# Attention phase: second batch's query transposes interleaved with the attention units, PSUM bank plan for transposes and head outputs, and softmax on negated scores

A Trainium2 kernel in raw Bass, reviewed for correctness before it was run.

## The reference

~~~python
import numpy as np
import jax
import jax.numpy as jnp
def _softmax(x, axis=-1):
    return jax.nn.softmax(x, axis=axis)
def _gelu(x):
    return jax.nn.gelu(x, approximate=True)
def _silu(x):
    return jax.nn.silu(x)
def _sigmoid(x):
    return jax.nn.sigmoid(x)
def _layernorm(x, axis=-1, eps=1e-05):
    m = jnp.mean(x, axis=axis, keepdims=True)
    v = jnp.var(x, axis=axis, keepdims=True)
    return (x - m) / jnp.sqrt(v + eps)
def _scatter_add(tgt, idx, src, axis=0):
    return tgt.at[idx].add(src)
def _segment_sum(src, seg, n):
    return jax.ops.segment_sum(src, seg, n)
kernel_name = 'mk_perceiver_d1_seqx_r2_b5b8dc'
def setup_inputs(seed: int=0):
    np.random.seed(seed)
    _w = jnp.asarray
    def _rec_inputs():
        import jax
        import jax.numpy as jnp
        _rk = jax.random.key(seed)
        x = -0.000125 + 0.9999 * jax.random.normal(jax.random.fold_in(_rk, 1), (2, 128, 2048), jnp.float32)
        _lenS = 128 - jax.random.randint(jax.random.fold_in(_rk, 7), (2,), 0, max(1, 128 // 4) + 1, jnp.int32)
        _lenS2 = 2048 - jax.random.randint(jax.random.fold_in(_rk, 8), (2,), 0, max(1, 2048 // 4) + 1, jnp.int32)
        _ctx_4096P = jax.random.normal(jax.random.fold_in(_rk, 11), (2, 16, 2048), jnp.float32)
        _ctx_4096c = jax.random.dirichlet(jax.random.fold_in(_rk, 511), 0.3 * jnp.ones((16,), jnp.float32), (2, 2048))
        _ctx_4096t = jnp.einsum('bsk,bkd->bsd', _ctx_4096c, _ctx_4096P)
        _ctx_4096t = _ctx_4096t * jax.lax.rsqrt(jnp.mean(jnp.square(_ctx_4096t)) + 1e-12) * 0.953939
        ctx_4096 = -5.72187e-05 + 0.999849 * (_ctx_4096t + 0.3 * jax.random.normal(jax.random.fold_in(_rk, 611), (2, 2048, 2048), jnp.float32))
        return (x, ctx_4096)
    x, ctx_4096 = _rec_inputs()
    def _L0_xattn_setup():
        import jax, jax.numpy as jnp
        import numpy as np
        QMIN = 0.0
        QMAX = 255.0
        def fake_quant(x, scale, zp):
            s = scale.reshape(())
            z = zp.reshape(())
            q = jnp.clip(jnp.round(x / s + z), QMIN, QMAX)
            return (q - z) * s
        key = jax.random.key(seed)
        k1, k2 = jax.random.split(key)
        B, M, K, N = (4, 1024, 2048, 2048)
        x1 = jax.random.normal(k1, (B, M, K), dtype=jnp.float32)
        x2 = jax.random.normal(k2, (B, K, N), dtype=jnp.float32)
        x1_scale = jnp.full((1,), 8.0 / 255.0, dtype=jnp.float32)
        x1_zp = jnp.full((1,), 128.0, dtype=jnp.float32)
        x2_scale = jnp.full((1,), 8.0 / 255.0, dtype=jnp.float32)
        x2_zp = jnp.full((1,), 128.0, dtype=jnp.float32)
        return {'x1': x1, 'x2': x2, 'x1_scale': x1_scale, 'x1_zp': x1_zp, 'x2_scale': x2_scale, 'x2_zp': x2_zp}
    _L0_xattn_all = _L0_xattn_setup()
    _L0_xattn_in = {k: v for k, v in _L0_xattn_all.items() if k in ('x1_scale', 'x1_zp', 'x2_scale', 'x2_zp')}
    del _L0_xattn_all
    def _L0_attn_setup():
        import jax, jax.numpy as jnp
        import numpy as np
        HIDDEN = 2048
        NUM_HEADS = 32
        HEAD_DIM = HIDDEN // NUM_HEADS
        B, S = (2, 512)
        def _alibi_slopes(n):
            start = 2.0 ** (-2.0 ** (-(np.log2(n) - 3)))
            return np.array([start ** (i + 1) for i in range(n)], dtype=np.float32)
        key = jax.random.key(seed)
        k1, k2, k3, k4 = jax.random.split(key, 4)
        hidden_states = jax.random.normal(k1, (B, S, HIDDEN), jnp.float32)
        Wq = jax.random.normal(k2, (HIDDEN, HIDDEN), jnp.float32) * 0.02
        Wkv = jax.random.normal(k3, (HIDDEN, 2 * HEAD_DIM), jnp.float32) * 0.02
        Wo = jax.random.normal(k4, (HIDDEN, HIDDEN), jnp.float32) * 0.02
        return {'hidden_states': hidden_states, 'Wq': Wq, 'Wkv': Wkv, 'Wo': Wo}
    _L0_attn_all = _L0_attn_setup()
    _L0_attn_in = {k: v for k, v in _L0_attn_all.items() if k in ('Wq', 'Wkv', 'Wo')}
    del _L0_attn_all
    def _L0_ffn_setup():
        import jax, jax.numpy as jnp
        import numpy as np
        IN_FEATURES = 2048
        OUT_FEATURES = 2048
        WBITS = 4
        GROUPSIZE = 128
        PACK_FACTOR = 32 // WBITS
        MASK = (1 << WBITS) - 1
        def _unpack4(packed, axis_len):
            shifts = jnp.arange(PACK_FACTOR, dtype=jnp.int32) * WBITS
            nib = packed[..., :, None] >> shifts & MASK
            return nib.reshape(*packed.shape[:-1], axis_len)
        key = jax.random.key(seed)
        k1, k2, k3, k4, k5 = jax.random.split(key, 5)
        x = jax.random.normal(k1, (4, 1024, IN_FEATURES), dtype=jnp.float32)
        qweight = jax.random.randint(k2, (IN_FEATURES * WBITS // 32, OUT_FEATURES), jnp.iinfo(jnp.int32).min, jnp.iinfo(jnp.int32).max, dtype=jnp.int32)
        num_groups = IN_FEATURES // GROUPSIZE
        qzeros = jax.random.randint(k3, (num_groups, OUT_FEATURES * WBITS // 32), jnp.iinfo(jnp.int32).min, jnp.iinfo(jnp.int32).max, dtype=jnp.int32)
        scales = jax.random.uniform(k4, (num_groups, OUT_FEATURES), dtype=jnp.float32, minval=0.001, maxval=0.02)
        bias = jax.random.normal(k5, (OUT_FEATURES,), dtype=jnp.float32)
        return {'x': x, 'qweight': qweight, 'qzeros': qzeros, 'scales': scales, 'bias': bias}
    _L0_ffn_all = _L0_ffn_setup()
    _L0_ffn_in = {k: v for k, v in _L0_ffn_all.items() if k in ('qweight', 'qzeros', 'scales', 'bias')}
    del _L0_ffn_all
    return {'x': x, 'ctx_4096': ctx_4096, 'L0_xattn_x1_scale': _L0_xattn_in['x1_scale'], 'L0_xattn_x1_zp': _L0_xattn_in['x1_zp'], 'L0_xattn_x2_scale': _L0_xattn_in['x2_scale'], 'L0_xattn_x2_zp': _L0_xattn_in['x2_zp'], 'L0_attn_Wq': _L0_attn_in['Wq'], 'L0_attn_Wkv': _L0_attn_in['Wkv'], 'L0_attn_Wo': _L0_attn_in['Wo'], 'L0_ffn_qweight': _L0_ffn_in['qweight'], 'L0_ffn_qzeros': _L0_ffn_in['qzeros'], 'L0_ffn_scales': _L0_ffn_in['scales'], 'L0_ffn_bias': _L0_ffn_in['bias']}
def reference(x, ctx_4096, L0_xattn_x1_scale, L0_xattn_x1_zp, L0_xattn_x2_scale, L0_xattn_x2_zp, L0_attn_Wq, L0_attn_Wkv, L0_attn_Wo, L0_ffn_qweight, L0_ffn_qzeros, L0_ffn_scales, L0_ffn_bias):
    import jax
    import jax.numpy as jnp
    def _L0_xattn_ref(x1, x2, x1_scale, x1_zp, x2_scale, x2_zp):
        import jax, jax.numpy as jnp
        import numpy as np
        QMIN = 0.0
        QMAX = 255.0
        def fake_quant(x, scale, zp):
            s = scale.reshape(())
            z = zp.reshape(())
            q = jnp.clip(jnp.round(x / s + z), QMIN, QMAX)
            return (q - z) * s
        q1 = fake_quant(x1, x1_scale, x1_zp)
        q2 = fake_quant(x2, x2_scale, x2_zp)
        return jnp.matmul(q1, q2)
    def _L0_attn_ref(hidden_states, Wq, Wkv, Wo):
        import jax, jax.numpy as jnp
        import numpy as np
        HIDDEN = 2048
        NUM_HEADS = 32
        HEAD_DIM = HIDDEN // NUM_HEADS
        B, S = (2, 512)
        def _alibi_slopes(n):
            start = 2.0 ** (-2.0 ** (-(np.log2(n) - 3)))
            return np.array([start ** (i + 1) for i in range(n)], dtype=np.float32)
        b, s, h = hidden_states.shape
        scale = HEAD_DIM ** (-0.5)
        q = (hidden_states @ Wq).reshape(b, s, NUM_HEADS, HEAD_DIM)
        kv = hidden_states @ Wkv
        k, v = (kv[..., :HEAD_DIM], kv[..., HEAD_DIM:])
        scores = jnp.einsum('bqhd,bkd->bhqk', q, k) * scale
        pos = jnp.arange(s)
        slopes = jnp.asarray(_alibi_slopes(NUM_HEADS))
        bias = slopes[:, None, None] * (pos[None, None, :] - pos[None, :, None]).astype(jnp.float32)
        causal = pos[None, :] <= pos[:, None]
        scores = jnp.where(causal[None, None], scores + bias[None], -jnp.inf)
        attn = jax.nn.softmax(scores, axis=-1)
        out = jnp.einsum('bhqk,bkd->bqhd', attn, v).reshape(b, s, h)
        return out @ Wo
    def _L0_ffn_ref(x, qweight, qzeros, scales, bias):
        import jax, jax.numpy as jnp
        import numpy as np
        IN_FEATURES = 2048
        OUT_FEATURES = 2048
        WBITS = 4
        GROUPSIZE = 128
        PACK_FACTOR = 32 // WBITS
        MASK = (1 << WBITS) - 1
        def _unpack4(packed, axis_len):
            shifts = jnp.arange(PACK_FACTOR, dtype=jnp.int32) * WBITS
            nib = packed[..., :, None] >> shifts & MASK
            return nib.reshape(*packed.shape[:-1], axis_len)
        shifts = jnp.arange(PACK_FACTOR, dtype=jnp.int32) * WBITS
        wq = qweight[:, None, :] >> shifts[None, :, None] & MASK
        wq = wq.reshape(IN_FEATURES, OUT_FEATURES)
        zq = _unpack4(qzeros, OUT_FEATURES) + 1
        g_idx = jnp.arange(IN_FEATURES, dtype=jnp.int32) // GROUPSIZE
        W = scales[g_idx] * (wq - zq[g_idx]).astype(scales.dtype)
        return jnp.einsum('bsi,io->bso', x, W) + bias
    x = x + _L0_xattn_ref(_layernorm(x, axis=-1), ctx_4096, L0_xattn_x1_scale, L0_xattn_x1_zp, L0_xattn_x2_scale, L0_xattn_x2_zp)
    x = x + _L0_attn_ref(_layernorm(x, axis=-1), L0_attn_Wq, L0_attn_Wkv, L0_attn_Wo)
    x = x + _L0_ffn_ref(_layernorm(x, axis=-1), L0_ffn_qweight, L0_ffn_qzeros, L0_ffn_scales, L0_ffn_bias)
    return x
_drawn_inputs = setup_inputs
def setup_inputs(seed=0):
    import zlib
    import numpy as np
    out = dict(_drawn_inputs(seed))
    spreads = {}
    factors = {'L0_attn_Wq': 8.0, 'L0_attn_Wkv': 6.825, 'L0_attn_Wo': 6.852, 'L0_ffn_bias': 3.145}
    for name, (base, spread) in spreads.items():
        noise = np.random.default_rng([zlib.crc32(name.encode()), seed]).standard_normal(out[name].shape)
        drawn = base * np.exp(spread * noise) if base else spread * noise
        out[name] = jnp.asarray(drawn.astype(out[name].dtype))
    for name, factor in factors.items():
        out[name] = (out[name] * factor).astype(out[name].dtype)
    return out
~~~

## The kernel before

This version passed the check below.

Parts that the change does not touch are left out, as marked.

~~~python
import numpy as np
import concourse.bass as bass
from concourse import mybir
from contextlib import ExitStack
F32 = mybir.dt.float32
F32R = mybir.dt.float32r
BF16 = mybir.dt.bfloat16
U8 = mybir.dt.uint8
U16 = mybir.dt.uint16
I32 = mybir.dt.int32
ALU = mybir.AluOpType
ACT = mybir.ActivationFunctionType
AXX = mybir.AxisListType.X
P = 128
B = 2
D = 2048
KT = D // P
CH = 512
NCH = D // CH
HEADS = 32
DH = D // HEADS
GRP = 4
PAIRS = KT // GRP
UNITS = B * GRP
EPS = 1e-5
QSHIFT = 128.0
MASKED = -3.0e38
RAW = 2
SPLIT = 4
Q8 = 4
AHEAD = SPLIT
BITS = 4
GROUPSIZE = 128
QROWS = D * BITS // 32
HALVES = QROWS // P
PACK = 32 // BITS
PER_GROUP = GROUPSIZE // PACK
CTX_TILES = B * KT
GROUPS = D // GROUPSIZE
NPAIR = KT // 2
CBLK = 32
W_KV, W_Q, W_O, W_F, W_END = 0, 1, 1 + KT, 1 + 2 * KT, 1 + 3 * KT
POOL_UPPER = (W_O + 2, W_O + 3)
POOL_LOWER = (W_KV, W_O + 2, W_O + 3, W_F, W_F + 1, W_F + 2)
# ... lines 45 to 50 left out
def perceiver(nc, x, ctx_in, s1, z1, s2, z2, wq, wkv, wo, qweight, qzeros, scales, bias, out):
# ... lines 52 to 55 left out
    with ExitStack() as ec:
        def sb(name, shape, dt):
            return ec.enter_context(nc.sbuf_tensor(name, shape, dt))
        def sem(name):
            return ec.enter_context(nc.semaphore(name))
        resid = sb("resid", [P, B, D], F32)
        with nc.sbuf_tensor("qt_lo", [P, B, KT, P], F32R) as qt_lo:
            pass
        work = sb("work", [P, B, D], F32)
        xt_hi = sb("xt_hi", [P, KT, B * P], F32R)
        xt_lo = sb("xt_lo", [P, KT, B * P], F32R)
        raw = sb("raw", [P, RAW, D], F32)
        w_hi = sb("w_hi", [P, SPLIT, D], F32R)
        with nc.sbuf_tensor("ctx_raw", [P, Q8, D], F32) as ctx_raw:
# ... lines 70 to 72 left out
        with nc.sbuf_tensor("k_split", [P, 2, B, 2, P], F32R) as k_split:
            pass
        arena_end = sb("arena_end", [P, D], F32)
        alibi = sb("alibi", [P, GRP, 2 * PAIRS, P], F32)
        with nc.sbuf_tensor("early", [P, B, D], F32) as early:
            pass
        with nc.sbuf_tensor("qt_hi", [P, B, KT, P], F32R) as qt_hi:
# ... lines 80 to 83 left out
        k_t = sb("k_t", [P, B * P], F32)
        v_rows = sb("v_rows", [P, B, DH], F32)
        ident = sb("ident", [P, P], F32)
        ident16 = sb("ident16", [P, P], BF16)
        ones16 = sb("ones16", [P, P], BF16)
# ... lines 89 to 94 left out
        rowterm = sb("rowterm", [P, B], F32)
        sums = sb("sums", [P, B, NCH], F32)
        sq_sum = sb("sq_sum", [P, B], F32)
        neg_mean = sb("neg_mean", [P, B], F32)
        warm = sb("warm", [P, 1], F32)
        eps_col = sb("eps_col", [P, 1], F32)
        stats = sb("stats", [P, NCH, 6], F32)
        mv = sb("mv", [P, B, 2], F32)
        var = sb("var", [P, B], F32)
        sd = sb("sd", [P, B], F32)
        nt = sb("nt", [P, 4], F32)
        rstd = sb("rstd", [P, B], F32)
        mx = sb("mx", [P, 2, 8], F32)
        neg_mx = sb("neg_mx", [P, 2, 8], F32)
        den = sb("den", [P, 2, 8], F32)
        rden = sb("rden", [P, 2, 8], F32)
        group_of = sb("group_of", [P, HALVES, P], F32R)
        rsum = sb("rsum", [P, B * P], F32R)
        part_lo = sb("part_lo", [P, 2], F32)
        one_row = sb("one_row", [P, 1], F32)
        q8 = arena[:, 0:D].bitcast(U8).rearrange("p (s n) -> p s n", s=4)
        q16 = arena[:, D:2 * D].bitcast(BF16).rearrange("p (s n) -> p s n", s=2)
        at = arena_end[:].bitcast(BF16).rearrange("p (k m) -> p k m", k=KT)
        prob_slots = [arena[:, 0:D // 2], arena[:, D // 2:D], arena_end[:, D // 2:D]]
        prob_t = arena[:, D:2 * D].rearrange("p (s n) -> p s n", s=2)
# ... lines 120 to 127 left out
        rtmp = kv_t[:]
        scale = alibi[:].rearrange("p g h k -> p (g h k)").rearrange("p (h n) -> p h n", h=HALVES)
        alibi_flat = alibi[:].rearrange("p g h k -> p g (h k)")
        bank = ec.enter_context(nc.psum_tensor("bank", [P, 8, CH], F32))
        x_loaded = [sem(f"x_loaded{b}") for b in range(B)]
# ... lines 133 to 170 left out
        hi_out = sem("hi_out")
        lo_out = sem("lo_out")
        split_hi = sem("split_hi")
        split_lo = sem("split_lo")
# ... lines 175 to 180 left out
        v_out = sem("v_out")
        q_out = sem("q_out")
        qt_done = sem("qt_done")
        qt_hi_out = sem("qt_hi_out")
        qt_lo_out = sem("qt_lo_out")
        score_done = sem("score_done")
        score_out = sem("score_out")
        mx_set = sem("mx_set")
        exp_done = sem("exp_done")
        prob_set = sem("prob_set")
# ... lines 191 to 209 left out
        def raw_slot(w):
            return w % RAW
        def raw_arrivals(w):
            return 16 * ((w - W_Q) // RAW + 1)
        COLSUM_BANK = (4, 3)
        AT_BANK = 6
        def tr_bank(n, g):
            return g % 3 if n == 0 else 4 * (n % B) + g
        def nibble_slot(m):
            return work[:, 1, :] if m == 0 else raw[:, m % RAW, :]
        def nibble_values(m, e):
            return nibble_slot(m).bitcast(BF16).rearrange("p (n e) -> p n e", e=2)[:, :, e]
        def prob(u):
            return prob_slots[u % len(prob_slots)]
        def product_done(engine, stage, b):
            if b == 0:
                engine.wait_ge(gemm_done, stage + 1)
            else:
                engine.wait_ge(w_used, W_Q + KT * (stage + 1))
        def lower_part(engine, w):
            if w in POOL_LOWER:
                engine.wait_ge(pool_lo, POOL_LOWER.index(w) + 1)
            else:
                engine.wait_ge(split_lo, w + 1 - sum(v < w for v in POOL_LOWER))
        def upper_part(engine, w):
            engine.wait_ge(split_hi, w + 1 - sum(v < w for v in POOL_UPPER))
        @block.sync
        def _(sp):
# ... lines 238 to 248 left out
            sp.wait_ge(a8_set, 2)
            sp.dma_start(work[:, 1, :].rearrange("p (t n) -> p t n", t=KT), wkv_tile).then_inc(wkv_loaded, 16)
            ctx_groups(KT // Q8, CTX_TILES // Q8)
            for k in range(RAW):
# ... lines 253 to 264 left out
            for k in range(6):
                load_weight(wo_tiles, W_O, k)
            sp.wait_ge(lo_out, 4 * 2 * B)
            sp.wait_ge(corr_zero, 1)
            for blk in range(3):
# ... lines 270 to 287 left out
            for b in range(B):
                for n in range(NCH):
                    sp.wait_ge(final_set, NCH * b + n + 1)
                    sp.dma_start(out[b, :, n * CH:(n + 1) * CH], work[:, b, n * CH:(n + 1) * CH]).then_inc(stored, 16)
            sp.wait_ge(stored, 16 * B * NCH)
        @block.gpsimd
        def _(pool):
# ... lines 295 to 343 left out
            nc.gpsimd.tensor_tensor(w_lo[:, W_KV % SPLIT, :], work[:, 1, :],
                                    w_hi[:, W_KV % SPLIT, :].bitcast(F32), ALU.subtract).then_inc(pool_lo, 1)
            pool.wait_ge(ctx_mm, CTX_TILES)
            nc.gpsimd.memset(k_split[:].bitcast(F32), 0.0).then_inc(k_zero, 1)
            for w in POOL_UPPER:
# ... lines 349 to 352 left out
                nc.gpsimd.tensor_tensor(w_lo[:, w % SPLIT, :], raw[:, raw_slot(w), :],
                                        w_hi[:, w % SPLIT, :].bitcast(F32), ALU.subtract).then_inc(pool_lo, 1)
            pool.wait_ge(lo_out, 4 * 2 * B)
            link(nc.gpsimd.memset(zraw.bitcast(F32), 0.0))
            nc.gpsimd.memset(corr[:], 0.0).then_inc(corr_zero, 1)
            pool.wait_ge(scale_set, HALVES)
            for w in POOL_LOWER[-3:]:
# ... lines 360 to 362 left out
                nc.gpsimd.tensor_tensor(w_lo[:, w % SPLIT, :], nibble_values(m, e), scale[:, m // 4, :],
                                        ALU.mult).then_inc(pool_lo, 1)
        @block.scalar
        def _(act):
# ... lines 367 to 370 left out
            def squares_of(n):
# ... lines 372 to 377 left out
                nc.scalar.activation(sd[:, b:b + 1], sq_sum[:, b:b + 1], ACT.Sqrt, bias=eps_col[:],
                                     scale=1.0 / D).then_inc(sd_set, 1)
            def round_ctx(g, s):
                act.wait_ge(ctx_loaded[s], g * 16 + 16)
                nc.scalar.activation(q8[:, s], ctx_raw[:, s, :], ACT.Identity, bias=prm[:, 3:4],
                                     scale=inv[:, 2:3]).then_inc(ctx_q, 1)
            def quantise_rows(b):
                act.wait_ge(norm1, b + 1)
                nc.scalar.activation(a8[:, b * D:(b + 1) * D], work[:, b, :], ACT.Identity, bias=prm[:, 1:2],
                                     scale=inv[:, 0:1]).then_inc(a8_set, 1)
            def upper(n, g):
                b = n % B
                act.wait_ge(tr_done, 4 * (n if n < B else n - B) + g + 1)
                nc.scalar.activation(xt_hi[:, 4 * g:4 * g + 4, b * P:(b + 1) * P],
                                     bank[:, tr_bank(n, g), :].rearrange("p (t m) -> p t m", t=4),
                                     ACT.Copy).then_inc(hi_out, 1)
            def upper_w(w):
                if w == W_KV:
# ... lines 396 to 400 left out
                source = work[:, 1, :] if w == W_KV else raw[:, raw_slot(w), :]
                nc.scalar.activation(w_hi[:, w % SPLIT, :], source, ACT.Copy).then_inc(split_hi, 1)
            act.dma_start(resid[:, 0, :], x[0]).then_inc(x_loaded[0], 16)
            act.wait_ge(prm_set, 1)
# ... lines 405 to 436 left out
            for w in range(SPLIT, W_O):
                upper_w(w)
                if w == SPLIT + 1:
                    act.wait_ge(kv_out, 1)
                    for a in range(2):
                        act.dma_start(k_t[a * DH:(a + 1) * DH, :], kv_t[0:DH, :]).then_inc(k_dup, 16)
                if w == SPLIT + 4:
                    act.wait_ge(k_dup, 2 * 16)
                    act.wait_ge(k_zero, 1)
                    for a in range(2):
                        nc.scalar.activation(k_split[a * DH:(a + 1) * DH, 0, :, a, :],
                                             k_t[a * DH:(a + 1) * DH, :].rearrange("p (b k) -> p b k", b=B),
                                             ACT.Copy).then_inc(k_hi_set, 1)
            def q_rows(b):
                product_done(act, 0, b)
                for n in range(NCH):
                    nc.scalar.activation(work[:, b, n * CH:(n + 1) * CH], bank[:, 4 * b + n, :],
                                         ACT.Copy).then_inc(q_out, 1)
            def q_t_hi(b):
                for g in range(4):
                    act.wait_ge(qt_done, 4 * b + g + 1)
                    nc.scalar.activation(qt_hi[:, b, 4 * g:4 * g + 4, :],
                                         bank[:, 4 * b + g, :].rearrange("p (t m) -> p t m", t=4),
                                         ACT.Copy).then_inc(qt_hi_out, 1)
            q_rows(0)
            upper_w(W_O)
            q_t_hi(0)
            upper_w(W_O + 1)
            def exps(u):
                act.wait_ge(mx_set, u + 1)
                for h in range(2 * PAIRS):
                    c = slice(h * P, (h + 1) * P)
                    ins = nc.scalar.activation(prob(u)[:, c], prob(u)[:, c], ACT.Exp,
                                               bias=neg_mx[:, u % 2, h:h + 1], accum_out=den[:, u % 2, h:h + 1])
                    if h % PAIRS == PAIRS - 1:
                        ins.then_inc(exp_done, 1)
            def probs_t_out(u):
                act.wait_ge(pt_done, 2 * u + 1)
                if u >= 2:
                    act.wait_ge(av_done, u - 1)
                nc.scalar.activation(prob_t[:, u % 2, 0:CH], bank[:, 4, :], ACT.Copy).then_inc(pt_out_act, 1)
            def heads_hi(u):
                b, g = divmod(u, GRP)
                act.wait_ge(av_done, u + 1)
                nc.scalar.activation(xt_hi[:, 4 * g:4 * g + 4, b * P:(b + 1) * P],
                                     bank[:, 6 + u % 2, :].rearrange("p (t m) -> p t m", t=4),
                                     ACT.Copy).then_inc(hi_out, 1)
            exps(0)
            q_rows(1)
            exps(1)
            q_t_hi(1)
            probs_t_out(0)
            for u in range(2, UNITS):
                exps(u)
                probs_t_out(u - 1)
                heads_hi(u - 2)
            probs_t_out(UNITS - 1)
            heads_hi(UNITS - 2)
            heads_hi(UNITS - 1)
            nc.scalar.activation(warm[:], eps_col[:], ACT.Sqrt)
            for w in range(W_O + SPLIT, W_F - 1):
                upper_w(w)
            def less_eight(m):
                act.wait_ge(nib_set, m + 1)
                nc.scalar.activation(nibble_slot(m).bitcast(BF16), nibble_slot(m).bitcast(U16), ACT.Copy,
                                     bias=-8.0).then_inc(d8_set, 1)
            less_eight(0)
            upper_w(W_F - 1)
            act.wait_ge(bias_loaded, 16 * 2)
            nc.scalar.activation(corr_r[:], corr[:], ACT.Copy).then_inc(corr_hi, 1)
            less_eight(1)
            squares_of(4)
# ... lines 509 to 519 left out
        def _(dve):
# ... lines 521 to 525 left out
            def moments(b):
                for c in range(NCH):
                    ins = nc.vector.bn_stats(stats[:, c, :], resid[:, b, c * CH:(c + 1) * CH])
                link(ins)
                link(nc.vector.bn_aggr(mv[:, b, :], stats[:].rearrange("p c s -> p (c s)")))
                nc.vector.tensor_scalar(var[:, b:b + 1], mv[:, b, 1:2], EPS, None, ALU.add).then_inc(var_set, 1)
            def mean_of(n):
                b = n % B
                link(nc.vector.reduce_sum(mv[:, b, 0:1], sums[:, b, :], AXX))
                link(nc.vector.tensor_scalar(mv[:, b, 0:1], mv[:, b, 0:1], 1.0 / D, None, ALU.mult))
                nc.vector.tensor_scalar(neg_mean[:, b:b + 1], mv[:, b, 0:1], -1.0, None,
                                        ALU.mult).then_inc(mean_set, 1)
            def variance_of(n):
                b = n % B
                dve.wait_ge(sq_set, n - 2)
                link(nc.vector.tensor_scalar(var[:, b:b + 1], sq_sum[:, b:b + 1], 1.0 / D, EPS, ALU.mult, ALU.add))
            def reciprocal_sd(n):
                b = n % B
# ... lines 544 to 553 left out
            def remainder(n, g):
                b = n % B
                dve.wait_ge(hi_out, 4 * n + g + 1)
                nc.vector.tensor_tensor(xt_lo[:, 4 * g:4 * g + 4, b * P:(b + 1) * P],
                                        bank[:, tr_bank(n, g), :].rearrange("p (t m) -> p t m", t=4),
                                        xt_hi[:, 4 * g:4 * g + 4, b * P:(b + 1) * P].bitcast(F32),
                                        ALU.subtract).then_inc(lo_out, 1)
            def remainder_w(w):
                upper_part(dve, w)
                nc.vector.tensor_tensor(w_lo[:, w % SPLIT, :], raw[:, raw_slot(w), :],
                                        w_hi[:, w % SPLIT, :].bitcast(F32), ALU.subtract).then_inc(split_lo, 1)
            dve.wait_ge(prm_loaded, 64)
            link(nc.vector.reciprocal(inv[:], prm[:]))
            link(nc.vector.tensor_scalar(dif[:], prm[:], -1.0, QSHIFT, ALU.mult, ALU.add))
            link(nc.vector.tensor_tensor(ss[:], prm[:, 0:1], prm[:, 2:3], ALU.mult))
            nc.vector.tensor_scalar(kdd[:], dif[:, 1:2], dif[:, 3:4], float(D), ALU.mult, ALU.mult).then_inc(prm_set, 1)
            dve.wait_ge(prm_set, 1)
            nc.vector.memset(sel, 0.0).then_inc(sel_zero, 1)
# ... lines 572 to 597 left out
            def convert_ctx(s):
                nc.vector.tensor_scalar(q16[:, s % 2], q8[:, s], -QSHIFT, None, ALU.add).then_inc(ctx_c, 1)
            def colsums(b):
                dve.wait_ge(ctx_mm, KT * (b + 1))
                if b == 1:
                    dve.wait_ge(tr_done, 4)
                nc.vector.tensor_copy(work[:, 0, 0:CH], bank[:, COLSUM_BANK[b], :]).then_inc(colsum_out, 1)
            def first_residual(b):
                for n in range(NCH):
# ... lines 607 to 678 left out
            dve.wait_ge(vt_done, 1)
            nc.vector.tensor_copy(v_rows[:], bank[:, 7, B * P:B * P + B * DH].rearrange("p (b d) -> p b d", b=B)
                                  ).then_inc(v_out, 1)
            for w in range(SPLIT, W_O):
                remainder_w(w)
                if w == SPLIT + 4:
                    dve.wait_ge(k_hi_set, 2)
                    for a in range(2):
                        half = slice(a * DH, (a + 1) * DH)
                        nc.vector.tensor_tensor(k_split[half, 1, :, a, :],
                                                k_t[half, :].rearrange("p (b k) -> p b k", b=B),
                                                k_split[half, 0, :, a, :].bitcast(F32),
                                                ALU.subtract).then_inc(k_lo_set, 1)
            def q_t_lo(b):
                dve.wait_ge(qt_done, 4 * b + 4)
                for g in range(4):
                    dve.wait_ge(qt_hi_out, 4 * b + g + 1)
                    nc.vector.tensor_tensor(qt_lo[:, b, 4 * g:4 * g + 4, :],
                                            bank[:, 4 * b + g, :].rearrange("p (t m) -> p t m", t=4),
                                            qt_hi[:, b, 4 * g:4 * g + 4, :].bitcast(F32),
                                            ALU.subtract).then_inc(qt_lo_out, 1)
            def biased_scores(u):
                g = u % GRP
                dve.wait_ge(score_done, u + 1)
                if u >= 3:
                    dve.wait_ge(pt_done, 2 * (u - 2))
                for a in range(2):
                    ins = nc.vector.scalar_tensor_tensor(out=prob(u)[:, a * CH:(a + 1) * CH],
                                                         in0=bank[:, 2 * (u % 2) + a, :], scalar=DH ** -0.5,
                                                         in1=alibi_flat[:, g, a * CH:(a + 1) * CH], op0=ALU.mult, op1=ALU.add)
                ins.then_inc(score_out, 1)
            def maxima(u):
                dve.wait_ge(score_out, u + 1)
                link(nc.vector.reduce_max(mx[:, u % 2, :], prob(u).rearrange("p (h k) -> p h k", k=P), AXX))
                nc.vector.tensor_scalar(neg_mx[:, u % 2, :], mx[:, u % 2, :], -1.0, None, ALU.mult).then_inc(mx_set, 1)
            def over_sum(u):
                for a in range(2):
                    h = slice(a * PAIRS, (a + 1) * PAIRS)
                    dve.wait_ge(exp_done, 2 * u + a + 1)
                    link(nc.vector.reciprocal(rden[:, u % 2, h], den[:, u % 2, h]))
                    half = prob(u)[:, a * CH:(a + 1) * CH].rearrange("p (h k) -> p h k", k=P)
                    nc.vector.tensor_tensor(half, half, rden[:, u % 2, h].unsqueeze(2).to_broadcast([P, PAIRS, P]),
                                            ALU.mult).then_inc(prob_set, 1)
            def probs_t_out(u):
                dve.wait_ge(pt_done, 2 * u + 2)
                if u >= 2:
                    dve.wait_ge(av_done, u - 1)
                nc.vector.tensor_copy(prob_t[:, u % 2, CH:2 * CH], bank[:, 5, :]).then_inc(pt_out_dve, 1)
            def heads_lo(u):
                b, g = divmod(u, GRP)
                dve.wait_ge(hi_out, 4 * B + u + 1)
                nc.vector.tensor_tensor(xt_lo[:, 4 * g:4 * g + 4, b * P:(b + 1) * P],
                                        bank[:, 6 + u % 2, :].rearrange("p (t m) -> p t m", t=4),
                                        xt_hi[:, 4 * g:4 * g + 4, b * P:(b + 1) * P].bitcast(F32),
                                        ALU.subtract).then_inc(lo_out, 1)
            remainder_w(W_O)
            q_t_lo(0)
            remainder_w(W_O + 1)
            for u in range(2):
                biased_scores(u)
                maxima(u)
            over_sum(0)
            q_t_lo(1)
            for u in range(1, UNITS):
                if u + 1 < UNITS:
                    biased_scores(u + 1)
                    maxima(u + 1)
                probs_t_out(u - 1)
                over_sum(u)
                if u >= 2:
                    heads_lo(u - 2)
            probs_t_out(UNITS - 1)
            heads_lo(UNITS - 2)
            heads_lo(UNITS - 1)
            def nibbles(m):
                h, s = divmod(m, 4)
                dve.wait_ge(packed_loaded, 16 * (h + 1))
                if m >= 3:
                    lower_part(dve, W_F + 2 * (m - RAW))
                    lower_part(dve, W_F + 2 * (m - RAW) + 1)
                elif m >= 1:
                    lower_part(dve, W_F - 3 + m)
# ... lines 761 to 770 left out
            link(ins)
            link(nc.vector.tensor_scalar(corr_z[rows, :], zi, -1.0, 7.0, ALU.mult, ALU.add))
            remainder_w(W_O + 8)
            nc.vector.tensor_tensor(corr[rows, :], corr[rows, :], corr_z[rows, :], ALU.mult).then_inc(corr_set, 1)
            for h in range(HALVES):
                remainder_w(W_O + 9 + 2 * h)
                dve.wait_ge(scales_loaded, 16 * (GROUPS // HALVES) * (h + 1))
                link(nc.vector.tensor_copy(scale_hi[:, h], scale[:, h]))
                remainder_w(W_O + 10 + 2 * h)
                nc.vector.tensor_tensor(scale[:, h], scale[:, h], scale_hi[:, h], ALU.subtract).then_inc(scale_set, 1)
            remainder_w(W_O + 13)
            dve.wait_ge(scale_set, HALVES)
# ... lines 783 to 787 left out
            def ffn_upper(w):
# ... lines 789 to 791 left out
                nc.vector.tensor_tensor(w_hi[:, w % SPLIT, :], nibble_values(m, e), scale_hi[:, m // 4, :],
                                        ALU.mult).then_inc(split_hi, 1)
            def ffn_lower(w):
                m, e = divmod(w - W_F, 2)
                nc.vector.tensor_tensor(w_lo[:, w % SPLIT, :], nibble_values(m, e), scale[:, m // 4, :],
                                        ALU.mult).then_inc(split_lo, 1)
            def second_residual(b):
                product_done(dve, 1, b)
# ... lines 800 to 807 left out
            nc.vector.scalar_tensor_tensor(out=corr_r[:], in0=corr_r[:].bitcast(F32), scalar=part_lo[:, 0:1],
                                           in1=corr[:], op0=ALU.mult, op1=ALU.add).then_inc(corr_split, 1)
            second_residual(0)
            mean_of(4)
# ... lines 812 to 832 left out
            nc.vector.scalar_tensor_tensor(out=rsum[:], in0=rsum_t.bitcast(F32), scalar=part_lo[:, 1:2], in1=rtmp,
                                           op0=ALU.mult, op1=ALU.add).then_inc(rs_out, 1)
            for m in range(2, NPAIR):
                ffn_upper(W_F + 2 * m)
# ... lines 837 to 841 left out
            for b in range(B):
                for n in range(NCH):
                    c = slice(n * CH, (n + 1) * CH)
                    dve.wait_ge(ffn_done, NCH * b + n + 1)
                    nc.vector.tensor_tensor(work[:, b, c], bank[:, 4 * b + n, :], resid[:, b, c],
                                            ALU.add).then_inc(final_set, 1)
        @block.tensor
        def _(pe):
# ... lines 850 to 856 left out
            def ctx_tile(b, k, slot, start, stop):
# ... lines 858 to 862 left out
                for n in range(NCH):
                    r = P // NCH * n
                    ins = mm(bank[r:r + P // NCH, COLSUM_BANK[b], :], ones16[:, 0:P // NCH],
                             q16[:, slot, n * CH:(n + 1) * CH], start=start, stop=stop)
                ins.then_inc(ctx_mm, 1)
            def ctx_pairs(b, first):
# ... lines 869 to 874 left out
            def zero_point(b):
                pe.wait_ge(colsum_out, b + 1)
                for n in range(NCH):
                    mm(bank[:, 4 * b + n, :], sel[:, n, :], work[:, 0, 0:CH], start=False,
                       stop=True).then_inc(ctx_done, 1)
            def transposes(n):
                b = n % B
                pe.wait_ge(norm_set, n + 1)
                for t in range(KT):
                    if n < B:
                        rows = work[:, b, t * P:(t + 1) * P]
                    else:
                        h, r = divmod(t, PACK)
                        j = r // 2 + 4 * (r % 2)
                        rows = work[:, b, :].rearrange("m (h p j) -> m h j p", h=HALVES, j=PACK)[:, h, j, :]
                    if n == 0 and t == 12:
                        pe.wait_ge(lo_out, 1)
                    ins = nc.tensor.transpose(bank[:, tr_bank(n, t // 4), (t % 4) * P:(t % 4 + 1) * P], rows, ident[:])
                    if t % 4 == 3:
                        ins.then_inc(tr_done, 1)
            def product(w, k, b):
                slot, m = w % SPLIT, slice(b * P, (b + 1) * P)
                for left, right, first, last in ((xt_hi, w_hi, True, False), (xt_hi, w_lo, False, False),
                                                 (xt_lo, w_hi, False, True)):
                    for n in range(NCH):
                        ins = mm(bank[:, 4 * b + n, :], left[:, k, m], right[:, slot, n * CH:(n + 1) * CH],
                                 start=first and k == 0, stop=last and k == KT - 1)
                        if last and w == W_END - 1:
                            ins.then_inc(ffn_done, 1)
                if b == B - 1 and w < W_END - 1:
                    ins.then_inc(w_used, 1)
                if k == KT - 1 and b < B - 1 and w < W_F:
                    ins.then_inc(gemm_done, 1)
            def keys_values():
                lower_part(pe, W_KV)
                pe.wait_ge(lo_out, 8)
                for k in range(KT):
                    c = slice(k * P, (k + 1) * P)
                    for left, right, first, last in ((w_hi, xt_hi, True, False), (w_hi, xt_lo, False, False),
                                                     (w_lo, xt_hi, False, True)):
                        ins = mm(bank[:, 7, 0:B * P], left[:, 0, c], right[:, k, :],
                                 start=first and k == 0, stop=last and k == KT - 1)
                ins.then_inc(w_used, 1)
            def q_transposes(b):
                pe.wait_ge(q_out, 4 * b + 4)
                for t in range(KT):
                    ins = nc.tensor.transpose(bank[:, 4 * b + t // 4, (t % 4) * P:(t % 4 + 1) * P],
                                              work[:, b, t * P:(t + 1) * P], ident[:])
                    if t % 4 == 3:
                        ins.then_inc(qt_done, 1)
            def value_rows():
                pe.wait_ge(kv_out, 1)
                for b in range(B):
                    ins = nc.tensor.transpose(bank[:, 7, B * P + b * DH:B * P + (b + 1) * DH],
                                              kv_t[DH:P, b * P:(b + 1) * P], ident[DH:P, DH:P])
                ins.then_inc(vt_done, 1)
            pe.wait_ge(idents_set, 3)
            first_transposes(0)
            pe.wait_ge(at_set, 2)
            for k in range(9):
                if k == 7:
                    first_transposes(1)
# ... lines 937 to 942 left out
            for k in range(5):
                if k == 4:
                    transposes(0)
                pe.wait_ge(ctx_c, KT + k + 1)
                ctx_tile(1, k, k % 2, k == 0, False)
            ctx_pairs(1, 5)
            zero_point(1)
            def scores(u):
                b, g = divmod(u, GRP)
                if u == 0:
                    pe.wait_ge(qt_lo_out, 4)
                    pe.wait_ge(k_lo_set, 2)
                if u == GRP:
                    pe.wait_ge(qt_lo_out, 8)
                if u >= 2:
                    pe.wait_ge(score_out, u - 1)
                for t in range(PAIRS):
                    for q_part, part, first, last in ((qt_hi, 0, True, False), (qt_hi, 1, False, False),
                                                      (qt_lo, 0, False, True)):
                        ins = mm(bank[:, 2 * (u % 2) + t // 2, (t % 2) * 2 * P:(t % 2 + 1) * 2 * P],
                                 q_part[:, b, PAIRS * g + t, :], k_split[:, part, b].rearrange("p a k -> p (a k)"),
                                 start=first, stop=last)
                ins.then_inc(score_done, 1)
            for k, b in gemm_order(AHEAD - 1, AHEAD):
                if (k, b) == (0, 1):
                    pe.wait_ge(epi1, 2)
                    transposes(1)
                    keys_values()
                    value_rows()
                    pe.wait_ge(v_out, 1)
                if (k, b) == (KT - 3, 1):
                    q_transposes(0)
                if (k, b) == (KT - 1, 1):
                    scores(0)
                    scores(1)
                lower_part(pe, W_Q + k)
                pe.wait_ge(lo_out, 4 * (b + 1))
                product(W_Q + k, k, b)
            def probs_t(u):
                if u == 0:
                    pe.wait_ge(qt_lo_out, 8)
                else:
                    pe.wait_ge(pt_out_act, u)
                    pe.wait_ge(pt_out_dve, u)
                for a in range(2):
                    pe.wait_ge(prob_set, 2 * u + a + 1)
                    for t in range(PAIRS):
                        h = a * PAIRS + t
                        ins = nc.tensor.transpose(bank[:, 4 + a, t * P:(t + 1) * P],
                                                  prob(u)[:, h * P:(h + 1) * P], ident[:])
                    ins.then_inc(pt_done, 1)
            def attend(u):
                b = u // GRP
                pe.wait_ge(pt_out_act, u + 1)
                pe.wait_ge(pt_out_dve, u + 1)
                if u >= 2:
                    pe.wait_ge(lo_out, 4 * B + u - 1)
                for a in range(2):
                    ins = mm(bank[a * DH:(a + 1) * DH, 6 + u % 2, :], v_rows[:, b, :],
                             prob_t[:, u % 2, :].rearrange("p (t a q) -> p a t q", t=PAIRS, a=2)[:, a],
                             start=True, stop=True)
                ins.then_inc(av_done, 1)
            def out_product(k, b):
                pe.wait_ge(lo_out, 4 * B + k // PAIRS + 1 + GRP * b)
                lower_part(pe, W_O + k)
                product(W_O + k, k, b)
            q_transposes(1)
            for u in range(UNITS):
                if u + 2 < UNITS:
                    scores(u + 2)
                if u == UNITS - 1:
                    out_product(1, 0)
                probs_t(u)
                if u == UNITS - 2:
                    pe.wait_ge(score_out, UNITS)
                    out_product(0, 0)
                if u == UNITS - 1:
                    out_product(2, 0)
                if u >= 1:
                    attend(u - 1)
            for k, b in gemm_order(AHEAD, AHEAD):
                if b == 0 and k < 3:
                    continue
                if (k, b) == (0, 1):
                    attend(UNITS - 1)
                    pe.wait_ge(lo_out, 4 * 2 * B)
                if (k, b) == (KT - 1, 1):
                    transposes(2)
                out_product(k, b)
            def row_sums():
                pe.wait_ge(lo_out, 4 * 3 * B)
                for k in range(KT):
                    for part in (xt_hi, xt_lo):
                        ins = mm(bank[:, 7, 0:B * P], group_of[:, k // PACK, :], part[:, k, :],
                                 start=k == 0 and part is xt_hi, stop=k == KT - 1 and part is xt_lo)
                ins.then_inc(rs_done, 1)
            pe.wait_ge(masks_set, 3)
            pe.wait_ge(corr_split, 1)
            for k, b in gemm_order(AHEAD, AHEAD):
# ... lines 1042 to 1047 left out
                if (k, b) == (1, 1):
                    for i in range(B):
                        for n in range(NCH):
                            mm(bank[:, 4 * i + n, :], rsum[:, i * P:(i + 1) * P], corr_r[:, n * CH:(n + 1) * CH],
                               start=False, stop=False)
                upper_part(pe, W_F + k)
                lower_part(pe, W_F + k)
                pe.wait_ge(lo_out, 4 * (2 * B + b + 1))
                product(W_F + k, k, b)
_INS = ['x', 'ctx_4096', 'L0_xattn_x1_scale', 'L0_xattn_x1_zp', 'L0_xattn_x2_scale', 'L0_xattn_x2_zp',
        'L0_attn_Wq', 'L0_attn_Wkv', 'L0_attn_Wo', 'L0_ffn_qweight', 'L0_ffn_qzeros', 'L0_ffn_scales', 'L0_ffn_bias']
def kernel(**inputs):
# ... lines 1060 to 1065 left out
    for name in _INS:
        a = _np.ascontiguousarray(inputs[name])
        arrays[f"in_{name}"] = a
        args.append(nc.dram_tensor(f"in_{name}", a.shape, _mybir.dt.from_np(a.dtype), kind="ExternalInput").ap())
    args.append(nc.dram_tensor("out_x", (B, P, D), _mybir.dt.float32, kind="ExternalOutput").ap())
# ... lines 1071 to 1074 left out
~~~

## The change

The second batch's query transposes used to occupy banks 4–7 and finish before the first probability transpose. They are now done one group of four at a time through bank 7, one group per attention unit, so the tensor engine reaches the probabilities sooner. Head outputs stay in bank 6 until bank 7 is free again, then alternate. Scores are stored negated, so a single minimum reduction gives the negated row maximum, and the exponential applies `scale=-1.0`, which removes one vector instruction and the `mx` buffer.

~~~diff
--- before.py
+++ after.py
@@ -103,9 +103,8 @@
         var = sb("var", [P, B], F32)
         sd = sb("sd", [P, B], F32)
         nt = sb("nt", [P, 4], F32)
         rstd = sb("rstd", [P, B], F32)
-        mx = sb("mx", [P, 2, 8], F32)
         neg_mx = sb("neg_mx", [P, 2, 8], F32)
         den = sb("den", [P, 2, 8], F32)
         rden = sb("rden", [P, 2, 8], F32)
         group_of = sb("group_of", [P, HALVES, P], F32R)
@@ -218,8 +217,12 @@
         def nibble_slot(m):
             return work[:, 1, :] if m == 0 else raw[:, m % RAW, :]
         def nibble_values(m, e):
             return nibble_slot(m).bitcast(BF16).rearrange("p (n e) -> p n e", e=2)[:, :, e]
+        def q_t_bank(b, g):
+            return g if b == 0 else 7
+        def heads_bank(u):
+            return 6 if u <= GRP else 6 + u % 2
         def prob(u):
             return prob_slots[u % len(prob_slots)]
         def product_done(engine, stage, b):
             if b == 0:
@@ -451,23 +454,23 @@
                 product_done(act, 0, b)
                 for n in range(NCH):
                     nc.scalar.activation(work[:, b, n * CH:(n + 1) * CH], bank[:, 4 * b + n, :],
                                          ACT.Copy).then_inc(q_out, 1)
-            def q_t_hi(b):
-                for g in range(4):
-                    act.wait_ge(qt_done, 4 * b + g + 1)
-                    nc.scalar.activation(qt_hi[:, b, 4 * g:4 * g + 4, :],
-                                         bank[:, 4 * b + g, :].rearrange("p (t m) -> p t m", t=4),
-                                         ACT.Copy).then_inc(qt_hi_out, 1)
+            def q_t_hi(b, g):
+                act.wait_ge(qt_done, 4 * b + g + 1)
+                nc.scalar.activation(qt_hi[:, b, 4 * g:4 * g + 4, :],
+                                     bank[:, q_t_bank(b, g), :].rearrange("p (t m) -> p t m", t=4),
+                                     ACT.Copy).then_inc(qt_hi_out, 1)
             q_rows(0)
             upper_w(W_O)
-            q_t_hi(0)
+            for g in range(4):
+                q_t_hi(0, g)
             upper_w(W_O + 1)
             def exps(u):
                 act.wait_ge(mx_set, u + 1)
                 for h in range(2 * PAIRS):
                     c = slice(h * P, (h + 1) * P)
-                    ins = nc.scalar.activation(prob(u)[:, c], prob(u)[:, c], ACT.Exp,
+                    ins = nc.scalar.activation(prob(u)[:, c], prob(u)[:, c], ACT.Exp, scale=-1.0,
                                                bias=neg_mx[:, u % 2, h:h + 1], accum_out=den[:, u % 2, h:h + 1])
                     if h % PAIRS == PAIRS - 1:
                         ins.then_inc(exp_done, 1)
             def probs_t_out(u):
@@ -478,19 +481,19 @@
             def heads_hi(u):
                 b, g = divmod(u, GRP)
                 act.wait_ge(av_done, u + 1)
                 nc.scalar.activation(xt_hi[:, 4 * g:4 * g + 4, b * P:(b + 1) * P],
-                                     bank[:, 6 + u % 2, :].rearrange("p (t m) -> p t m", t=4),
+                                     bank[:, heads_bank(u), :].rearrange("p (t m) -> p t m", t=4),
                                      ACT.Copy).then_inc(hi_out, 1)
             exps(0)
             q_rows(1)
-            exps(1)
-            q_t_hi(1)
-            probs_t_out(0)
-            for u in range(2, UNITS):
+            for u in range(1, UNITS):
                 exps(u)
                 probs_t_out(u - 1)
-                heads_hi(u - 2)
+                if u <= GRP:
+                    q_t_hi(1, u - 1)
+                if u >= 2:
+                    heads_hi(u - 2)
             probs_t_out(UNITS - 1)
             heads_hi(UNITS - 2)
             heads_hi(UNITS - 1)
             nc.scalar.activation(warm[:], eps_col[:], ACT.Sqrt)
@@ -688,30 +691,28 @@
                         nc.vector.tensor_tensor(k_split[half, 1, :, a, :],
                                                 k_t[half, :].rearrange("p (b k) -> p b k", b=B),
                                                 k_split[half, 0, :, a, :].bitcast(F32),
                                                 ALU.subtract).then_inc(k_lo_set, 1)
-            def q_t_lo(b):
-                dve.wait_ge(qt_done, 4 * b + 4)
-                for g in range(4):
-                    dve.wait_ge(qt_hi_out, 4 * b + g + 1)
-                    nc.vector.tensor_tensor(qt_lo[:, b, 4 * g:4 * g + 4, :],
-                                            bank[:, 4 * b + g, :].rearrange("p (t m) -> p t m", t=4),
-                                            qt_hi[:, b, 4 * g:4 * g + 4, :].bitcast(F32),
-                                            ALU.subtract).then_inc(qt_lo_out, 1)
+            def q_t_lo(b, g):
+                dve.wait_ge(qt_hi_out, 4 * b + g + 1)
+                nc.vector.tensor_tensor(qt_lo[:, b, 4 * g:4 * g + 4, :],
+                                        bank[:, q_t_bank(b, g), :].rearrange("p (t m) -> p t m", t=4),
+                                        qt_hi[:, b, 4 * g:4 * g + 4, :].bitcast(F32),
+                                        ALU.subtract).then_inc(qt_lo_out, 1)
             def biased_scores(u):
                 g = u % GRP
                 dve.wait_ge(score_done, u + 1)
                 if u >= 3:
                     dve.wait_ge(pt_done, 2 * (u - 2))
                 for a in range(2):
                     ins = nc.vector.scalar_tensor_tensor(out=prob(u)[:, a * CH:(a + 1) * CH],
-                                                         in0=bank[:, 2 * (u % 2) + a, :], scalar=DH ** -0.5,
-                                                         in1=alibi_flat[:, g, a * CH:(a + 1) * CH], op0=ALU.mult, op1=ALU.add)
+                                                         in0=bank[:, 2 * (u % 2) + a, :], scalar=-DH ** -0.5,
+                                                         in1=alibi_flat[:, g, a * CH:(a + 1) * CH], op0=ALU.mult, op1=ALU.subtract)
                 ins.then_inc(score_out, 1)
             def maxima(u):
                 dve.wait_ge(score_out, u + 1)
-                link(nc.vector.reduce_max(mx[:, u % 2, :], prob(u).rearrange("p (h k) -> p h k", k=P), AXX))
-                nc.vector.tensor_scalar(neg_mx[:, u % 2, :], mx[:, u % 2, :], -1.0, None, ALU.mult).then_inc(mx_set, 1)
+                nc.vector.tensor_reduce(neg_mx[:, u % 2, :], prob(u).rearrange("p (h k) -> p h k", k=P), AXX,
+                                        ALU.min).then_inc(mx_set, 1)
             def over_sum(u):
                 for a in range(2):
                     h = slice(a * PAIRS, (a + 1) * PAIRS)
                     dve.wait_ge(exp_done, 2 * u + a + 1)
@@ -727,25 +728,27 @@
             def heads_lo(u):
                 b, g = divmod(u, GRP)
                 dve.wait_ge(hi_out, 4 * B + u + 1)
                 nc.vector.tensor_tensor(xt_lo[:, 4 * g:4 * g + 4, b * P:(b + 1) * P],
-                                        bank[:, 6 + u % 2, :].rearrange("p (t m) -> p t m", t=4),
+                                        bank[:, heads_bank(u), :].rearrange("p (t m) -> p t m", t=4),
                                         xt_hi[:, 4 * g:4 * g + 4, b * P:(b + 1) * P].bitcast(F32),
                                         ALU.subtract).then_inc(lo_out, 1)
             remainder_w(W_O)
-            q_t_lo(0)
+            for g in range(4):
+                q_t_lo(0, g)
             remainder_w(W_O + 1)
             for u in range(2):
                 biased_scores(u)
                 maxima(u)
             over_sum(0)
-            q_t_lo(1)
             for u in range(1, UNITS):
                 if u + 1 < UNITS:
                     biased_scores(u + 1)
                     maxima(u + 1)
                 probs_t_out(u - 1)
                 over_sum(u)
+                if u <= GRP:
+                    q_t_lo(1, u - 1)
                 if u >= 2:
                     heads_lo(u - 2)
             probs_t_out(UNITS - 1)
             heads_lo(UNITS - 2)
@@ -914,15 +917,16 @@
                                                      (w_lo, xt_hi, False, True)):
                         ins = mm(bank[:, 7, 0:B * P], left[:, 0, c], right[:, k, :],
                                  start=first and k == 0, stop=last and k == KT - 1)
                 ins.then_inc(w_used, 1)
-            def q_transposes(b):
+            def q_transposes(b, g):
                 pe.wait_ge(q_out, 4 * b + 4)
-                for t in range(KT):
-                    ins = nc.tensor.transpose(bank[:, 4 * b + t // 4, (t % 4) * P:(t % 4 + 1) * P],
-                                              work[:, b, t * P:(t + 1) * P], ident[:])
-                    if t % 4 == 3:
-                        ins.then_inc(qt_done, 1)
+                if b == 1 and g > 0:
+                    pe.wait_ge(qt_lo_out, 4 * b + g)
+                for t in range(4):
+                    ins = nc.tensor.transpose(bank[:, q_t_bank(b, g), t * P:(t + 1) * P],
+                                              work[:, b, (4 * g + t) * P:(4 * g + t + 1) * P], ident[:])
+                ins.then_inc(qt_done, 1)
             def value_rows():
                 pe.wait_ge(kv_out, 1)
                 for b in range(B):
                     ins = nc.tensor.transpose(bank[:, 7, B * P + b * DH:B * P + (b + 1) * DH],
@@ -951,10 +955,10 @@
                 b, g = divmod(u, GRP)
                 if u == 0:
                     pe.wait_ge(qt_lo_out, 4)
                     pe.wait_ge(k_lo_set, 2)
-                if u == GRP:
-                    pe.wait_ge(qt_lo_out, 8)
+                if b == 1:
+                    pe.wait_ge(qt_lo_out, 4 + g + 1)
                 if u >= 2:
                     pe.wait_ge(score_out, u - 1)
                 for t in range(PAIRS):
                     for q_part, part, first, last in ((qt_hi, 0, True, False), (qt_hi, 1, False, False),
@@ -970,18 +974,19 @@
                     keys_values()
                     value_rows()
                     pe.wait_ge(v_out, 1)
                 if (k, b) == (KT - 3, 1):
-                    q_transposes(0)
+                    for g in range(4):
+                        q_transposes(0, g)
                 if (k, b) == (KT - 1, 1):
                     scores(0)
                     scores(1)
                 lower_part(pe, W_Q + k)
                 pe.wait_ge(lo_out, 4 * (b + 1))
                 product(W_Q + k, k, b)
             def probs_t(u):
                 if u == 0:
-                    pe.wait_ge(qt_lo_out, 8)
+                    pe.wait_ge(q_out, 8)
                 else:
                     pe.wait_ge(pt_out_act, u)
                     pe.wait_ge(pt_out_dve, u)
                 for a in range(2):
@@ -994,26 +999,29 @@
             def attend(u):
                 b = u // GRP
                 pe.wait_ge(pt_out_act, u + 1)
                 pe.wait_ge(pt_out_dve, u + 1)
-                if u >= 2:
-                    pe.wait_ge(lo_out, 4 * B + u - 1)
+                if u == GRP + 1:
+                    pe.wait_ge(qt_lo_out, 8)
+                elif u >= 1:
+                    pe.wait_ge(lo_out, 4 * B + (u if u <= GRP else u - 1))
                 for a in range(2):
-                    ins = mm(bank[a * DH:(a + 1) * DH, 6 + u % 2, :], v_rows[:, b, :],
+                    ins = mm(bank[a * DH:(a + 1) * DH, heads_bank(u), :], v_rows[:, b, :],
                              prob_t[:, u % 2, :].rearrange("p (t a q) -> p a t q", t=PAIRS, a=2)[:, a],
                              start=True, stop=True)
                 ins.then_inc(av_done, 1)
             def out_product(k, b):
                 pe.wait_ge(lo_out, 4 * B + k // PAIRS + 1 + GRP * b)
                 lower_part(pe, W_O + k)
                 product(W_O + k, k, b)
-            q_transposes(1)
             for u in range(UNITS):
                 if u + 2 < UNITS:
                     scores(u + 2)
                 if u == UNITS - 1:
                     out_product(1, 0)
                 probs_t(u)
+                if u < GRP:
+                    q_transposes(1, u)
                 if u == UNITS - 2:
                     pe.wait_ge(score_out, UNITS)
                     out_product(0, 0)
                 if u == UNITS - 1:
~~~

## The check

The check is the build for the chip, then a run in the instruction-level simulator with its race detector on. The run must end, and the outputs must be finite and agree with the reference within bounds. The ways it can end:

A. it passes
B. a data race: two accesses to the same memory (SBUF, PSUM or DRAM) that nothing orders, a PSUM bank conflict among them
C. a semaphore race: a wait that different increments can meet, or an increment or clear that is not ordered with a wait and can change what the wait sees
D. deadlock or hang: instructions wait on each other for ever, whether the build finds the cycle, the simulator stops, or the run times out
E. NaN or inf turns up in an output or on the way
F. wrong values: finite, but they differ from the reference by more than the check allows
G. a read of memory that was never written or still holds another tile's data, or an access out of bounds
H. the build refuses the kernel: no space, an operand or instruction that the hardware rules do not allow, or a check of the builder such as low-precision accumulation
I. the chip stops the program with an error

## The review, before the run

**`qt_lo` over `work`.** This is the riskiest buffer. `qt_lo` is allocated and released immediately before `work` and has the same 16 KiB per partition, so it occupies the same bytes. `q_t_lo(b, g)` therefore overwrites `work[:, b, 512g:512g+512]`, which are the query rows.
- The old `dve.wait_ge(qt_done, 4 * b + 4)` is gone.
- What remains is `dve.wait_ge(qt_hi_out, 4 * b + g + 1)`. ACT raises that only after its own `act.wait_ge(qt_done, 4 * b + g + 1)`.
- Group g's transposes read columns `(4 * g + t) * P`, exactly the columns that get overwritten. Later groups read other columns, so the order suffices.
- For b=1 the rows now live until trip u=3. Their bytes already had to survive as `qt_lo` until `scores(7)`. The visible later writer, the m=0 nibble slot, follows `heads_lo(UNITS - 1)` on DVE.

**Bank 7.**
- The Q product's last read is `q_rows(1)`, and `q_transposes(1, 0)` waits for `q_out` 8.
- Groups 1–3 wait for `qt_lo_out` 5, 6 and 7, so both readers of the previous group are done.
- `attend(5)` is the first head output there and waits for `qt_lo_out` 8.
- `attend(7)` waits for `lo_out` 14, meaning heads 0–5 are out.

**Bank 6.**
- Units 0–4 share it. `attend(u)` for u=1..4 waits for `lo_out` 8+u, so heads 0..u−1 have been read by ACT and then DVE.
- `attend(6)` waits for 13, so unit 4 is out.
- `attend(0)` follows `q_out` 8 through `probs_t(0)`.
- The Trainium skill's PSUM page says two engines in one bank and quadrant collide even on reads. ACT and DVE reads here are chained by `hi_out` or `qt_hi_out`.

**Banks 4 and 5.** `probs_t(0)` now waits for `q_out` 8 instead of `qt_lo_out` 8. No query transpose enters these banks any more, so the `q_rows(1)` reads are the only ones to clear.

**Counts.** `qt_done`, `qt_hi_out` and `qt_lo_out` each reach 4 for b=0 and 8 for b=1. `scores(4..7)` wait for `qt_lo_out` 5..8, and each reads only its own group, `PAIRS * g + t`. Each of these semaphores is raised by one engine.

**Deadlock.**
- PE trip u issues `scores(u+2)`, `probs_t(u)`, `q_transposes(1,u)` and `attend(u-1)`.
- `scores(u+2)` for u≥2 needs `q_t_lo(1,u-2)`, from DVE trip u−1.
- `q_transposes(1,u)` needs `q_t_lo(1,u-1)` from DVE trip u. That needs `over_sum(u)` and ACT's `q_t_hi(1,u-1)`, whose transposes are from PE trip u−1.
- `attend(u-1)` up to unit 4 needs `heads_lo(u-2)`, also in DVE trip u. Its input is `attend(u-2)` from PE trip u−1.
- DVE trip u also needs `scores(u+1)` (PE trip u−1) and `probs_t(u-1)`. No edge points forward, and the last trips close the same way.

**Softmax buffers.**
- `maxima(u+1)` overwrites the `neg_mx` half used by `exps(u-1)`. `over_sum(u-1)` has already waited for both `exp_done` halves.
- `exps(u)` reuses `den` only after `maxima(u)`, which follows `over_sum(u-2)`.
- The probability slots keep their `pt_done` guard.

**Numerics.**
- `-DH ** -0.5` parses as −0.125, and subtracting `alibi` gives −(0.125·s + alibi).
- A masked entry becomes about +3.0e38, which is finite. The minimum ignores it because the diagonal is unmasked.
- The minimum is −max. The skill's ScalarE page gives the activation as `func(scale * in + bias)`, so the exponential sees s − max, and masked entries give 0.
- Removing the link is sound: one instruction now writes `neg_mx`, and it carries `mx_set`.

**Least trust.** The positional call `nc.vector.tensor_reduce(neg_mx..., prob..., AXX, ALU.min)` deserves the least. Its argument order matches `reduce_max` with an operator added, but no shown line uses it. Next come the left-out lines, if one still names `mx` or depends on the old transpose timing. `nc.vector.tensor_reduce` runs in fp32 along the free axis, which VectorE supports.

Chances: A 90, B 3, C 1, D 2, E 0.5, F 1, G 0.5, H 2, I 0.
Forecast: A

## The result

The version passed the check.

## Why

No run with a part left out is shown. The orderings below are read from the code, the pass agrees with them, and every "slip" is not run.

**`qt_lo` over the query rows in `work`.** Both start at the same place and have the same size per partition, so `q_t_lo(b, g)` overwrites `work[:, b, 512g:512g+512]`. PE's transposes of group g read exactly those columns. They raise `qt_done`, ACT waits for `4 * b + g + 1`, and DVE waits for ACT's `qt_hi_out`. The removed `dve.wait_ge(qt_done, 4 * b + 4)` also covered the other three groups, but those read other columns.

**Bank 7.** `if b == 1 and g > 0: pe.wait_ge(qt_lo_out, 4 * b + g)` gives 5, 6 and 7 for groups 1 to 3. DVE's read of a group follows ACT's, so both are over before PE writes the next group. Waiting for one less would let group g land while DVE had still to read group g−1. `attend(5)` is the first head output in bank 7, and it waits for `qt_lo_out` 8. With the old `6 + u % 2` for every unit, `attend(1)` would write bank 7 while a transposed group there may still be unread.

**Bank 6.** Units 0 to 4 share it. `attend(u)` for u = 1 to 4 waits for `lo_out` 8 + u, so head u−1 has been read. The old expression, 8 + u − 1, vouches only for heads up to u−2 and would leave head u−1 open to overwriting. From unit 5 the banks alternate. `attend(6)` waits for 13, which includes head 4, and `attend(7)` waits for 14, which includes head 5.

**Banks 4 and 5.** `probs_t(0)` overwrites the second batch's Q product. `pe.wait_ge(q_out, 8)` puts it after ACT has copied out all eight blocks. Keeping the old wait for `qt_lo_out` 8 would hang: in PE's order `probs_t(0)` stands in trip 0 before every `q_transposes(1, u)`, so PE would wait for results of its own later instructions.

**Score waits.** `scores(4)` stands in PE trip 2, and `q_transposes(1, 3)` stands after it in trip 3. The per-group `pe.wait_ge(qt_lo_out, 4 + g + 1)` asks for 5 there, raised by DVE in trip 1. The former wait for 8 would make PE wait on its own later trip. The group waits are also enough, since each unit reads only its own four entries, `PAIRS * g + t`.

**A tight trip.** `q_transposes(1, 3)` in PE trip 3 needs `qt_lo_out` 7, from DVE trip 3. Before that point DVE needs `scores(4)`, `probs_t(2)` and `q_transposes(1, 2)`, all from PE trip 2, and `exps(3)` from ACT. None of these waits on PE trip 3.

**Negated softmax.** `-DH ** -0.5` is −0.125, and `op1=ALU.subtract` yields −0.125·s − alibi, the exact negative of the old value. The minimum is therefore minus the old maximum, and `scale=-1.0` restores s − max before the exponential. Leaving out any one of the three sign changes would have changed the probabilities. Masked entries become about +3.0e38, lose the minimum to the unmasked diagonal, and give zero. `neg_mx` is now written by one instruction that carries `mx_set`, so the inner link is not needed.

The pass does not show whether the change saves time. It also gives no margins, and the left-out lines are covered only by the fact that the whole version passed.

## On a chip

The Trainium skill's ScalarE activation-table page gives the shipped `exp` fit a bound of 400 in its ulp metric. The PSUM reads and writes traced above are kept apart by semaphores in the code rather than by timing, but nothing shown ran on a chip.

## The review in hindsight

The forecast was right. The deciding step was to follow each bank's users with actual numbers: 5, 6, 7 and then 8 on `qt_lo_out` for bank 7, and 8 + u on `lo_out` while units 0 to 4 share bank 6. The per-column argument for `qt_lo` over `work` showed why the removed `qt_done` wait was not needed.

The deadlock section gave the trips in general form and closed with "the last trips close the same way" without counting them. Counted out, they do close: `attend(6)` in PE trip 7 needs `heads_lo(4)` from DVE trip 6, and `attend(7)` needs `heads_lo(5)` from DVE trip 7, whose input `attend(5)` is in PE trip 6.

The place it trusted least, the positional `nc.vector.tensor_reduce(...)` call, was accepted by the build, and the outputs agreed. The review could also have noted that every sign change is exact in floating point, which makes the new scores the exact negatives of the old ones.

## What to carry to other kernels

When a block of work is split into groups and spread over a loop, re-derive every wait that used the block's final count. A wait kept at the full count can ask an engine for its own later instructions, and a wait kept at the old distance can be one too small when two banks become one. When a buffer lies over its own source, check the overlap column by column before a broad wait is removed. When a value is negated through a pipeline, follow the sign through the combine, the reduction and the final scale together.
